# A change to a kernel

A Trainium2 kernel in raw Bass. Each change is traced through the code before it is run; then its result is given, and at the end why.

## The inputs

From the reference program:

~~~python
kernel_name = 'mk_gnn_preln_d2_gnn_r8_d6ea26'
~~~

The reference program's inputs, by name, type and shape:

~~~text
x: float32 [12500, 96]
src: int32 [400000]
dst: int32 [400000]
edge_attr_32: float32 [400000, 32]
edge_weight: float32 [400000]
L0_gnn_mW1: float32 [128, 96]
L0_gnn_mb1: float32 [96]
L0_gnn_mW2: float32 [96, 96]
L0_gnn_mb2: float32 [96]
L0_gnn_gW1: float32 [128, 96]
L0_gnn_gb1: float32 [96]
L0_gnn_gW2: float32 [96, 1]
L0_gnn_gb2: float32 [1]
L0_gnn_uW1: float32 [192, 96]
L0_gnn_ub1: float32 [96]
L0_gnn_uW2: float32 [96, 96]
L0_gnn_ub2: float32 [96]
L0_gnn_ln_g: float32 [96]
L0_gnn_ln_b: float32 [96]
L1_gnn_W0: float32 [96, 96]
L1_gnn_b0: float32 [96]
L1_gnn_W1: float32 [96, 96]
L1_gnn_b1: float32 [96]
L1_gnn_Wr0: float32 [96, 96]
L1_gnn_br0: float32 [96]
L1_gnn_Wr1: float32 [96, 96]
L1_gnn_br1: float32 [96]
~~~

## The kernel

This version passes the check below. Parts that the changes do not touch are left out, as marked.

~~~python
import contextlib
import concourse.bass as bass
import concourse.mybir as mybir
from concourse.alu_op_type import AluOpType as ALU
F32 = mybir.dt.float32
I32 = mybir.dt.int32
BF16 = mybir.dt.bfloat16
F16 = mybir.dt.float16
ACT = mybir.ActivationFunctionType
AX = mybir.AxisListType
N = 12500
E = 400000
D = 96
ED = 32
P = 128
EPS = 1e-5
TILES_PER_CHUNK = 7
CHUNK = P * TILES_PER_CHUNK
CHUNKS = -(-N // CHUNK)
NODES = CHUNKS * CHUNK
CF = TILES_PER_CHUNK * D
QUAD = 4
GROUP = 8
QUADS_PER_ITER = 4
GROUPS_PER_ITER = 2
TILES_PER_ITER = QUAD * QUADS_PER_ITER
ITERS = -(-E // (P * TILES_PER_ITER))
QUADS = ITERS * QUADS_PER_ITER
GROUPS = ITERS * GROUPS_PER_ITER
TILES = ITERS * TILES_PER_ITER
EDGES = TILES * P
WINDOW = 64
WINDOW_LOG2 = 6
ACC = NODES + WINDOW
GATE_ROW = D
DEG_ROW = D + 1
ACC_ROWS = D + 2
H2 = 2 * D
GB = GROUPS // 4
WEIGHT_LOADS = 17 + QUAD
# ... lines 41 to 46 stand in the diff
QUAD_SPARED = [min(QUAD - 1, max(0, PAD_TILES - QUAD * s)) for s in range(QUADS_PER_ITER)]
GROUP_SPARED = [min(GROUP - 1, max(0, PAD_TILES - GROUP * b)) for b in range(GROUPS_PER_ITER)]
HALF = CHUNK // 2
HALVES = 2 * CHUNKS
BLOCKS = CHUNKS * TILES_PER_CHUNK
FAN = 7
OCTET = 8
UNIT_QUADS = 18
SIDE = QUAD * UNIT_QUADS
UNITS = 20
SIDE_TILES = SIDE * UNITS
SIDE_QUADS = SIDE_TILES // QUAD
OCTETS = SIDE_TILES // OCTET
MAIN_TILES = TILES - SIDE_TILES
STEP_SIZE = (2, 3)
PAIR_GROUPS = sum(STEP_SIZE)
STEP_TILES = max(STEP_SIZE) * GROUP
UNIT_STEPS = 4
UNIT_GROUPS = UNIT_STEPS // 2 * PAIR_GROUPS
MAIN_GROUPS = MAIN_TILES // GROUP
LEAD_GROUPS = MAIN_GROUPS - UNITS * UNIT_GROUPS
LEAD_STEPS = 5
STEPS = LEAD_STEPS + UNIT_STEPS * UNITS
UNIT_SLOTS = [(k, slot) for k in range(LEAD_STEPS, LEAD_STEPS + UNIT_STEPS) for slot in range(STEP_SIZE[k % 2])]
STEPS_OF = [(STEPS + 1) // 2, STEPS // 2]
FANS = SIDE * FAN
QUAD_FANS = QUAD * FAN
HALF_BLOCKS = BLOCKS // 2
HALF_Z = HALF_BLOCKS * FAN
Z_PAD = HALF_Z + 1
SLOTS = 4
PIECES = 14
PIECE_BLOCKS = BLOCKS // PIECES
PIECE_Z = PIECE_BLOCKS * QUAD_FANS
HALF_PIECES = PIECES // 2
RING = 4
RING_TURNS = 2 * PIECES // RING
MIX_UNITS = HALVES // 2
MIX_AFTER = (2, 6)
MIX_STEPS_AT = (1, 3)
TANH_AFTER = (6, 12)
SEGMENT_AFTER = tuple(-(-(m + 1) * PIECES // UNIT_GROUPS) - 1 for m in range(UNIT_GROUPS))
ADD_PARTS = 6
ADD_PART = SIDE // ADD_PARTS
LATE_GROUPS = SIDE_TILES // GROUP
MASKED = MAIN_TILES - SIDE_TILES
PASSES = 2 * (N // WINDOW + 1)
NEVER = 1.0e6
ROUNDER = 12582912.0
CONV_SPARED = [min(GROUP - 1, max(0, PAD_TILES - GROUP * b)) for b in range(LEAD_GROUPS)]
SEG_CREDIT, ACC_CREDIT, SIDE_CREDIT = PAIR_GROUPS, PAIR_GROUPS, 1
BUILT_CREDIT, EVAC_CREDIT, EATEN_CREDIT, OUT_CREDIT = SLOTS, 1, RING, 2
SLICES = 5
SLICE = SIDE_TILES // SLICES
SLICE_ITERS = 3
BUILD_FROM = ITERS - OCTETS
PREP_STEPS = (18, 6, 8)
ALL_PREP = sum(PREP_STEPS)
UPD_ROWS = D + 3
def after(engine, semaphore, value):
    if not (isinstance(value, int) and value <= 0):
        engine.wait_ge(semaphore, value)
class Steps:
    def __init__(self, engine, semaphore, base):
        self.engine, self.semaphore, self.base, self.n = engine, semaphore, base, 0
    def did(self, instruction):
        self.n += 1
        return instruction.then_inc(self.semaphore, 1)
    def wait(self):
        self.engine.wait_ge(self.semaphore, self.base + self.n)
LN_CENTRE = 3
LN_STATS = 6
FIRST_READ = 4
FIRST_STEPS = FIRST_READ + 3
SRC_COPIES = 6
DEG_STEPS = 4
SECOND_X1 = 3
SECOND_CENTRED = SECOND_X1 + LN_CENTRE
SECOND_STEPS = SECOND_CENTRED + 2
COMB_READ = 1
COMB_STEPS = 2
def build(nc, io):
    ctx = contextlib.ExitStack()
    with ctx:
        def sb(name, shape, dt=F32):
            return ctx.enter_context(nc.sbuf_tensor(name, shape, dt))
        def ps(name, columns):
            return ctx.enter_context(nc.psum_tensor(name, [P, columns], F32))
        def sem(name):
            return ctx.enter_context(nc.semaphore(name))
# ... lines 137 to 140 left out
        src_table = dram("src_table", [CHUNKS, P, TILES_PER_CHUNK * H2])
# ... lines 142 to 152 left out
        src_rows = src_table.rearrange("c p (k f) -> (c p k) f", f=H2)
        conv_rows = [t.rearrange("c p (k f) -> (c p k) f", f=D) for t in conv_table]
        acc = sb("acc", [P, ACC])
        with contextlib.ExitStack() as edges_phase:
# ... lines 157 to 159 left out
            w_attr = sb_in(edges_phase, "w_attr", [P, QUAD * H2])
# ... lines 161 to 165 left out
        with contextlib.ExitStack() as source_phase:
            s_c0 = sb_in(source_phase, "s_c0", [P, TILES_PER_CHUNK * H2])
            w_src = sb_in(source_phase, "w_src", [D + 1, H2])
            centring = sb_in(source_phase, "centring", [D, D])
        with contextlib.ExitStack() as edges_phase:
            prod = sb_in(edges_phase, "prod", [P, QUAD, D])
            msg = [sb_in(edges_phase, f"msg{b}", [P, QUAD, ACC_ROWS]) for b in range(2)]
            hot = [sb_in(edges_phase, f"hot{b}", [P, QUAD, WINDOW]) for b in range(2)]
        with contextlib.ExitStack() as conv_phase:
            hot_own = [sb_in(conv_phase, f"conv_hot{b}", [P, GROUP * WINDOW]) for b in range(2)]
# ... lines 176 to 201 left out
        side_now = sb("side_now", [P, 5, OCTET])
        base_f = sb("base_f", [P, GROUPS])
        base_i = sb("base_i", [1, GROUPS], I32)
        first_base = sb("first_base", [P, GROUPS])
        rounds_i = sb("rounds_i", [P, 1], I32)
        rounds_f = sb("rounds_f", [P, 1])
        passes_i = sb("passes_i", [P, 1], I32)
        pass_f = sb("pass_f", [P, PASSES])
        pass_shift = sb("pass_shift", [P, PASSES])
        late_i = sb("late_i", [1, PASSES], I32)
        side_flag = sb("side_flag", [P, 1])
        side_ok = sb("side_ok", [P, SLICES])
        side_all = sb("side_all", [P, 4])
        iota_f = sb("iota_f", [P, WINDOW])
        iota_now = sb("iota_now", [P, WINDOW])
        iota_lo = sb("iota_lo", [P, P], BF16)
        iota_z = sb("iota_z", [P, 2 * Z_PAD], F16)
        dinv = sb("dinv", [P, CHUNKS * TILES_PER_CHUNK])
        ident = sb("ident", [P, P])
        ones = sb("ones", [P, P])
        zero = sb("zero", [P, 1])
        w2_mean = sb("w2_mean", [UPD_ROWS, 2])
        gate_w2 = sb("gate_w2", [P, D])
        gate_b2 = sb("gate_b2", [P, 1])
        gate_b2_half = sb("gate_b2_half", [P, 1])
        upd_top = sb("upd_top", [D, D])
        msg_upd = sb("msg_upd", [D + 1, D])
        upd_b1 = sb("upd_b1", [D, 1])
        upd_w2 = sb("upd_w2", [UPD_ROWS, D + 1])
        ln_g = sb("ln_g", [P, D])
        ln_b = sb("ln_b", [P, D])
        conv_w = [sb(f"conv_w{l}", [D, H2]) for l in range(2)]
        conv_b = [sb(f"conv_b{l}", [D, 1]) for l in range(2)]
        mix_b = [sb(f"mix_b{l}", [D, 1]) for l in range(2)]
        mix_b_half = [sb(f"mix_b_half{l}", [D, 1]) for l in range(2)]
        act_warm = sb("act_warm", [P, 1])
        x_c = [sb(f"x_c{p}", [P, CF]) for p in range(2)]
        buf_h = [sb(f"buf_h{p}", [P, CHUNK]) for p in range(2)]
        buf_b = [sb(f"buf_b{p}", [P, CHUNK]) for p in range(2)]
        hid_all = sb("hid", [P, QUADS_PER_ITER * QUAD * H2])
        s_c = [s_c0[:, :], hid_all[:, 0:TILES_PER_CHUNK * H2]]
        st = sb("st", [P, 12, TILES_PER_CHUNK])
        rstd = sb("rstd", [P, 3, TILES_PER_CHUNK])
        neg_half = sb("neg_half", [P, TILES_PER_CHUNK])
        h_c = [b[:, 0:CF] for b in buf_h]
        q_c = [buf_b[1][:, 0:CF], buf_q[:, :]]
        u_t = buf_b[0][0:UPD_ROWS, :]
        hc_c = [t_c[:, 0:CF], q_c[1]]
        centred_c = [b[:, 0:CF] for b in buf_b]
        scale_c = [b[0:D, :] for b in buf_h]
        add_c = [b[0:D, :] for b in buf_b]
        pre_c = [hid_all[0:D, CHUNK * p:CHUNK * (p + 1)] for p in range(2)]
        mix_s, dinv_c = buf_h[0][0:D, 0:HALF], buf_h[0][0:D, HALF:CHUNK]
        mix_a, mix_c = buf_b[0][0:D, 0:HALF], buf_b[0][0:D, HALF:CHUNK]
        tab_c = s_c0[:, 0:CF]
        src_ids = [sb(f"src_ids{b}", [P, GROUP], I32) for b in range(GROUPS_PER_ITER)]
        hid = [hid_all[:, QUAD * H2 * s:QUAD * H2 * (s + 1)].rearrange("p (t f) -> p t f", f=H2)
               for s in range(QUADS_PER_ITER)]
        logit = [b[:, CF:CF + QUAD] for b in buf_h]
        gate_t = [b[:, CF + QUAD:CF + 2 * QUAD] for b in buf_h]
        count_i = hid_all[:, QUAD * H2 * 3:QUAD * H2 * 3 + 2 * Z_PAD].bitcast(I32)
        rows_own = [hid_all[:, GROUP * D * b:GROUP * D * (b + 1)] for b in range(3)]
        rows_of = [[rows_own[0], rows_own[1]],
                   [feat_space[0][:, 0:GROUP * D], feat_space[1][:, 0:GROUP * D], rows_own[2]]]
        hots_of = [[hot_own[0][:, :], x_c[0][:, 0:GROUP * WINDOW]],
                   [hot_own[1][:, :], buf_h[1][:, 0:GROUP * WINDOW], buf_b[1][:, 0:GROUP * WINDOW]]]
        conv_g = [[t.rearrange("p (t f) -> p t f", f=D) for t in step] for step in rows_of]
        conv_s = [[t.rearrange("p (t w) -> p t w", w=WINDOW) for t in step] for step in hots_of]
        streams = hid_all[:, 3 * GROUP * D:]
        conv_ids = [streams[:, STEP_TILES * j:STEP_TILES * (j + 1)].bitcast(I32) for j in range(2)]
        conv_rel = [streams[:, STEP_TILES * j:STEP_TILES * (j + 1)] for j in range(2, 4)]
        conv_wt = [streams[:, STEP_TILES * j:STEP_TILES * (j + 1)] for j in range(4, 6)]
        side_base = streams[0:1, 6 * STEP_TILES:6 * STEP_TILES + SIDE].bitcast(I32)
        side_out = streams[0:D, 6 * STEP_TILES + SIDE:6 * STEP_TILES + SIDE + FANS]
        side_diag = prod[:, :, :].rearrange("p t f -> p (t f)")[:, 0:P]
        dst_f = setup_edges[:, 0:TILES]
        dst_i = dst_f.bitcast(I32)
        lim = setup_edges[:, TILES:TILES + 2 * GROUPS].rearrange("p (m g) -> p m g", m=2)
        span = sb("span", [GB, 2])
        top = sb("top", [P, 2])
# ... lines 282 to 291 stand in the diff
        side_ps = [px[0:D, 0:FANS], const[0:D, 0:FANS]]
        side_all_ps = px[:, 4 * D:4 * D + P]
        s_weights = sem("weights_in")
        s_edges = sem("edges_in")
        s_pool_const = sem("pool_const")
        s_setup = sem("setup_steps")
        s_setup_pe = sem("setup_pe")
        s_ready = sem("setup_ready")
        s_ones = sem("u_t_ones")
        s_w2 = sem("upd_w2_centred")
        s_bias = sem("bias_ready")
        s_x_in = [sem(f"x_in{p}") for p in range(2)]
        s_src = sem("src_stats")
        s_src_h = sem("src_h")
        s_src_pow = sem("src_pow")
        s_src_t = sem("src_transposed")
        s_src_ht = sem("src_ht")
        s_src_mm = sem("src_product")
        s_src_ev = sem("src_copied")
        s_h_out = [sem(f"h_out{p}") for p in range(2)]
        s_table_out = [sem(f"table_out{p}") for p in range(2)]
        s_ids = [sem(f"ids_in{b}") for b in range(GROUPS_PER_ITER)]
        s_attr = [sem(f"attr_in{b}") for b in range(GROUPS_PER_ITER)]
        s_gath = [sem(f"gathered{s}") for s in range(QUADS_PER_ITER)]
        s_attr_mm = sem("attr_product")
        s_added = sem("added")
        s_gelu = sem("gelu_done")
        s_prod = sem("gate_products")
        s_dotted = sem("gate_logits")
        s_tanh = sem("tanh_done")
        s_gcol = sem("gate_columns")
        s_gated = sem("gated")
        s_seg = sem("segment_sums")
        s_acc = sem("accumulated")
# ... lines 326 to 331 stand in the diff
        s_prep = sem("side_steps")
        s_prep_out = sem("side_rel_kept")
        s_pick = sem("side_picked")
        s_yz = sem("one_hots")
        s_built = sem("block_built")
        s_evac = sem("block_copied")
        s_block_out = [sem(f"blocks_kept{h}") for h in range(2)]
        s_feat_src = [sem(f"feat_src_out{p}") for p in range(2)]
        s_feat_in = [sem(f"feat_in{p}") for p in range(2)]
        s_feat_new = [sem(f"feat_new_out{p}") for p in range(2)]
        s_all = sem("side_checked")
        s_all_mm = sem("side_checks_spread")
        s_passes = sem("passes_ready")
        s_kept_out = [sem(f"hidden_kept{p}") for p in range(2)]
        s_passed = sem("passed")
        s_round = [sem(f"round{p}_open") for p in range(3)]
        s_acc0 = [sem(f"acc_zeroed{p}") for p in range(3)]
        s_up_in = [sem(f"upd_in{p}") for p in range(2)]
        s_up_u = sem("upd_hidden")
        s_up_g = sem("upd_gelu")
        s_up_mm = sem("upd_product")
        s_first = sem("upd_first_norm")
        s_first_pow = sem("upd_first_pow")
        s_deg = sem("upd_degrees")
        s_deg_pow = sem("upd_degree_pow")
        s_dinv = sem("upd_dinv")
        s_x_b = sem("upd_x_plus_b")
        s_second = sem("upd_second_norm")
        s_second_sq = sem("upd_second_squares")
        s_second_pow = sem("upd_second_pow")
        s_up_h = sem("upd_new_h")
        s_up_t = sem("upd_transposed")
        s_up_ht = sem("upd_ht")
        s_x1_out = sem("x1_out")
        s_dinv_out = sem("dinv_out")
        tb = [{k: sem(f"table{l}_{k}") for k in ("mm", "scaled", "out")} for l in range(2)]
        cv = [{k: sem(f"conv{l}_{k}") for k in
               ("hot", "weighted", "seg", "acc", "shift",
                "base", "eaten", "out", "added")} for l in range(2)]
        s_conv_ids = [sem(f"conv_ids{j}_in") for j in range(2)]
        s_conv_edges = [sem(f"conv_edges{j}_in") for j in range(2)]
        s_rows = [[sem(f"conv_rows{j}{slot}") for slot in range(STEP_SIZE[j])] for j in range(2)]
        s_chain = sem("side_chain")
        s_ring = [sem(f"ring{i}_in") for i in range(RING)]
        mx = {k: sem(f"mix_{k}") for k in ("in", "gate", "tanh", "steps", "done", "out")}
        cb = [{k: sem(f"comb{l}_{k}") for k in ("in0", "in1", "steps", "kept")} for l in range(2)]
        s_x1_in = [sem(f"x1_in{p}") for p in range(2)]
        s_out_t = sem("out_transposed")
        s_final = sem("out_steps")
        s_out = sem("out_stored")
        block = ctx.enter_context(nc.Block())
        def tiles(ap, f=D):
            return ap.rearrange("p (k f) -> p k f", f=f)
        def per_node(ap):
            return ap.unsqueeze(2).to_broadcast([P, TILES_PER_CHUNK, D])
        def per_feature(ap, k=TILES_PER_CHUNK):
            return ap.unsqueeze(1).to_broadcast([P, k, D])
        def chunk(t, c):
            return t[bass.ds(c, 1), :, :].rearrange("o p f -> (o p) f")
        def columns(t, c, rows):
            return t[0:rows, bass.ds(c * CHUNK, CHUNK)]
        def half_columns(t, c, i, rows):
            return t[0:rows, bass.ds(c * CHUNK + i * HALF, HALF)]
        def by_tile(ap):
            return ap.rearrange("r (p k) -> r k p", k=TILES_PER_CHUNK)
        def tile_cols(t, k, rows):
            return t[0:rows, k * P:(k + 1) * P]
        def node_cols(t, k, rows):
            return by_tile(t[0:rows, :])[:, k, :]
        def halves(ap):
            return ap[0:D, :].rearrange("r (b n) -> r b n", b=2)[:, :, 0:HALF]
        def split(ap):
            return ap.rearrange("r (b n) -> r b n", b=2)
        def table_slot(k):
            if k < 4:
                return pb[:, 512 * (k // 2) + H2 * (k % 2):512 * (k // 2) + H2 * (k % 2 + 1)]
            return sg[(k - 4) // 2][:, H2 * (k % 2):H2 * (k % 2 + 1)]
        TABLE_SLOTS = [(pb[:, 0:2 * H2], 0, 2), (pb[:, 512:512 + 2 * H2], 2, 2),
                       (sg[0][:, 0:2 * H2], 4, 2), (sg[1][:, 0:H2], 6, 1)]
        out_ps = [sg, table_ps]
        NODE_SLOTS = [(0, 4), (4, 3)]
        def rows_ps(l, p):
            return sg if l == 1 and p == 1 else table_ps
# ... lines 415 to 442 left out
        def load_rounds(eng):
            return eng.value_load(rounds_i[0:1, 0:1], min_val=1, max_val=N // WINDOW + 1)
# ... lines 445 to 487 left out
        def transposes(src):
            for k in range(TILES_PER_CHUNK):
                last = nc.tensor.transpose(pa[0:D, 512 * (k // 4) + P * (k % 4):512 * (k // 4) + P * (k % 4 + 1)],
# ... lines 491 to 493 left out
        def _(sp):
# ... lines 495 to 502 left out
            for name, t in (("gate_w2", gate_w2), ("gate_b2", gate_b2), ("ln_g", ln_g), ("ln_b", ln_b)):
# ... lines 504 to 506 left out
            for t in range(QUAD):
                sp.dma_start(w_attr[ED * t:ED * (t + 1), H2 * t:H2 * (t + 1)], io["w_attr"]).then_inc(s_weights, 16)
            sp.wait_ge(s_ready, 1)
            rounds = load_rounds(sp)
            def table(c, p):
                sp.wait_ge(s_src_ht, 4 * c + 4)
# ... lines 513 to 708 left out
        def _(pool):
            do = Steps(pool, s_pool_const, 0)
            for fill in (lambda: pool.memset(w_attr[:, :], 0.0),
# ... lines 712 to 715 left out
                         lambda: pool.iota(count_i, pattern=[[1, 2 * Z_PAD]], base=0, channel_multiplier=0),
# ... lines 717 to 766 left out
            def update(c, p, pair):
# ... lines 768 to 772 left out
                pool.tensor_copy(columns(acc, c, D), zero[0:D, :].to_broadcast([D, CHUNK])).then_inc(s_acc0[1], 1)
# ... lines 774 to 781 left out
            for l in range(2):
# ... lines 783 to 811 left out
                if l == 0:
                    wait_apart(pool, s_round[1], passes + 1)
                    pool.sem_inc(s_round[2], 1)
                    with pool.Fori(0, CHUNKS) as c:
                        pool.wait_ge(cb[0]["steps"], COMB_STEPS * c + COMB_READ)
                        pool.tensor_copy(columns(acc, c, D), zero[0:D, :].to_broadcast([D, CHUNK])).then_inc(s_acc0[2], 1)
        @block.tensor
        def _(pe):
# ... lines 820 to 824 left out
            for m, bank in ((0, pa), (1, pb)):
# ... lines 826 to 830 left out
            nc.tensor.matmul(sg[0][:, 0:GB], ones[0:GB, :], diag[:, 4, :], start=True, stop=True)
            for q in range(4):
                last = nc.tensor.matmul(sg[1][:, GB * q:GB * (q + 1)], ones[0:GB, :], diag[:, q, :],
# ... lines 834 to 836 left out
            def products(c, p):
                pe.wait_ge(s_src_ht, 4 * c + 2)
# ... lines 839 to 845 left out
            def source(c, p, pair):
                pe.wait_ge(s_src_h, c + 1)
                after(pe, s_src_ht, 4 * c)
# ... lines 849 to 855 left out
            def attr_product(n, s, free):
# ... lines 857 to 860 left out
                for h in range(2):
                    last = nc.tensor.matmul(
                        attr_ps[s % 2][:, 512 * h:512 * h + 2 * H2], attr[s // 2][:, P * (s % 2):P * (s % 2 + 1)],
                        w_attr[:, 2 * H2 * h:2 * H2 * (h + 1)], start=True, stop=True)
                last.then_inc(s_attr_mm, 1)
            def build_block(t, nb):
                y, z = y_s[t % SLOTS], z_s[t % SLOTS]
                pe.wait_ge(s_yz, nb * OCTET + (t + 1))
                pe.wait_ge(s_evac, nb * OCTET + (t + EVAC_CREDIT))
                for h in range(2):
                    for k in range(3):
                        op = nc.tensor.matmul(bd[:, 512 * h:512 * h + HALF_Z], y[:, k, :],
                                              z[:, Z_PAD * h:Z_PAD * h + HALF_Z], start=(k == 0), stop=(k == 2))
                op.then_inc(s_built, 1)
            def edges(it, n, first, last, build):
# ... lines 876 to 878 left out
                for s in range(QUADS_PER_ITER):
# ... lines 880 to 888 left out
                    for t in range(QUAD):
                        op = nc.tensor.matmul(sg[s // 2][0:ACC_ROWS, 0:WINDOW], msg[s % 2][:, t, :],
# ... lines 891 to 916 left out
            def update(c, p, pair):
# ... lines 918 to 920 left out
                for k in range(TILES_PER_CHUNK):
                    last = nc.tensor.matmul(node_slot(sg, k, D + 1), node_cols(u_t, k, UPD_ROWS), upd_w2[:, :],
# ... lines 923 to 939 left out
            for l in range(2):
                pe.wait_ge(tb[l]["scaled"], 2 * CHUNKS)
                def segment(k, j, m, slot, n0, u=0, s=cv[l]):
# ... lines 943 to 946 left out
                    for t in range(GROUP):
                        op = nc.tensor.matmul(sg[j][0:D, WINDOW * slot:WINDOW * (slot + 1)], conv_g[j][slot][:, t, :],
# ... lines 949 to 962 left out
                def mix_products(h, m=mx, l=l):
                    pe.wait_ge(m["in"], h * 32 + 32)
                    pe.wait_ge(m["done"], h + 1)
                    nc.tensor.matmul(gate_ps, conv_w[l][:, D:H2], feat_half[:, :], start=True, stop=True)
# ... lines 967 to 1004 left out
        def _(act):
# ... lines 1006 to 1014 left out
            def copy_transposed(c, p, pair, semaphore, kept):
                for k0, k1 in ((0, 4), (4, TILES_PER_CHUNK)):
                    nc.scalar.activation(h_t[p][0:D, P * k0:P * k1], pa[0:D, P * k0:P * k1], ACT.Copy).then_inc(semaphore, 1)
                after(act, kept[p], 16 * pair)
                for k0, k1 in ((0, 4), (4, TILES_PER_CHUNK)):
                    nc.scalar.activation(by_tile(feat_c[p][:, :])[:, k0:k1, :],
                                         pa[0:D, P * k0:P * k1].rearrange("r (k p) -> r k p", p=P),
                                         ACT.Copy).then_inc(semaphore, 1)
            def evacuate(c, p, pair):
                after(act, s_table_out[p], 16 * pair)
                after(act, s_h_out[p], 16 * pair)
                copies = [(s_c[p][:, H2 * k:H2 * (k + m)], bank) for bank, k, m in TABLE_SLOTS]
# ... lines 1027 to 1030 left out
            def source(c, p, pair):
                act.wait_ge(s_src_t, c + 1)
                after(act, s_src_mm, SRC_COPIES * (c - 1))
                copy_transposed(c, p, pair, s_src_ht, s_feat_src)
# ... lines 1035 to 1057 left out
            def keep_block(t, nb):
# ... lines 1059 to 1062 left out
                nc.scalar.activation(
                    blocks[h][:, :, FAN * t4:FAN * (t4 + 1)].rearrange("p (h b) d -> p h b d", h=2),
                    bd[:, :].rearrange("p (h z) -> p h z", h=2)[:, :, 0:HALF_Z].rearrange(
# ... lines 1066 to 1183 left out
        def _(dve):
# ... lines 1185 to 1213 left out
                if not is_at(c, 0):
                    new_source(c - 1, 1 - p)
            do = Steps(dve, s_setup, 0)
            dve.wait_ge(s_edges, 16)
            do.did(v.tensor_copy(rel[:, :], dst_i))
            do.wait()
            by_group = rel[:, :].rearrange("p (g t) -> p g t", t=GROUP)
            do.did(v.tensor_reduce(lim[:, 0, :], by_group, AX.X, ALU.min))
            do.did(v.tensor_reduce(lim[:, 1, :], by_group, AX.X, ALU.max))
            padded = rel[:, 0:PAD_GROUPS * GROUP]
            masked = dst_f[:, 0:PAD_GROUPS * GROUP]
            do.did(v.scalar_tensor_tensor(out=masked, in0=padded, scalar=float(N), in1=padded,
                                          op0=ALU.is_lt, op1=ALU.mult))
            do.wait()
            do.did(v.tensor_reduce(lim[:, 1, 0:PAD_GROUPS], masked.rearrange("p (g t) -> p g t", t=GROUP),
                                   AX.X, ALU.max))
            source(0, 0, 0)
            dve.wait_ge(s_setup_pe, 2)
            do.did(v.tensor_reduce(lim_g[:, 0, :], pa[0:GB, 0:512].rearrange("g (q p) -> g q p", p=P), AX.X, ALU.min))
            do.did(v.tensor_reduce(lim_g[:, 1, :], pb[0:GB, 0:512].rearrange("g (q p) -> g q p", p=P), AX.X, ALU.max))
            do.wait()
            do.did(v.tensor_tensor(lim_g[:, 2, :], lim_g[:, 1, :], lim_g[:, 0, :], ALU.subtract))
            do.wait()
            do.did(v.tensor_reduce(span[:, 0:1], lim_g[:, 2, :], AX.X, ALU.max))
            dve.wait_ge(s_pool_const, POOL_CONSTANTS)
            for q in range(4):
                do.did(v.tensor_scalar(diag[:, q, :], ident[0:GB, 0:GB], lim_g[:, 0, q:q + 1], None, ALU.mult))
            do.wait()
            do.did(v.tensor_scalar(diag[:, 4, :], ident[0:GB, 0:GB], span[:, 0:1], None, ALU.mult))
            dve.wait_ge(s_setup_pe, 3)
            do.did(v.tensor_reduce(top[:, 0:1], sg[0][:, 0:GB], AX.X, ALU.max))
            do.did(v.tensor_copy(first_base[:, :], sg[1][:, 0:GROUPS]))
            do.wait()
            do.did(v.tensor_scalar(top[:, 1:2], top[:, 0:1], 0.0, None, ALU.max))
            do.wait()
            do.did(v.tensor_copy(top_i[:, 0:1], top[:, 1:2]))
            do.wait()
            do.did(v.tensor_scalar(top_i[:, 1:2], top_i[:, 0:1], WINDOW_LOG2, None, ALU.arith_shift_right))
            do.wait()
            do.did(v.tensor_scalar(rounds_i[:, :], top_i[:, 1:2], 1, None, ALU.add))
            do.did(v.tensor_scalar(centring[:, :], ident[0:D, 0:D], -1.0 / D, None, ALU.add))
            dve.wait_ge(s_weights, 16 * WEIGHT_LOADS)
            do.wait()
            assert do.n == SETUP_STEPS
            dve.sem_inc(s_ready, 1)
            over_chunks(dve, source, begin=1)
            new_source(CHUNKS - 1, (CHUNKS - 1) % 2)
            def add_window(it, n, g, rows, first, s_sum, sums, s_done):
                start = dve.value_load(base_i[0:1, bass.ds(it * GROUPS_PER_ITER + g, 1)], min_val=0, max_val=NODES)
                window = acc[0:rows, bass.ds(start, WINDOW)]
                if not first:
                    dve.wait_ge(s_done, GROUPS_PER_ITER * n + g)
                dve.wait_ge(s_sum, sums)
                v.tensor_tensor(window, window, sg[g][0:rows, 0:WINDOW], ALU.add).then_inc(s_done, 1)
            def place_windows(do, slots, shift, flag):
                do.did(v.tensor_scalar(slots, iota_f[:, :], shift, None, ALU.add))
                do.did(v.tensor_scalar(base_f[:, :], first_base[:, :], shift, float(N), ALU.add, ALU.min))
                if flag is not None:
                    do.did(v.tensor_scalar(side_flag[:, :], flag, 0.0, None, ALU.is_equal))
                do.wait()
                do.did(v.tensor_copy(base_i[:, :], base_f[0:1, :]))
                do.wait()
            do = Steps(dve, s_counts, 0)
            do.did(v.tensor_copy(iota_f[:, :], count_i[:, 0:WINDOW]))
            do.did(v.tensor_copy(iota_lo[:, :], count_i[:, 0:P]))
            do.did(v.tensor_scalar(pass_f[:, :], count_i[:, 0:PASSES], float(WINDOW), None, ALU.mult))
            for h in range(2):
                do.did(v.tensor_copy(iota_z[:, Z_PAD * h:Z_PAD * h + HALF_Z], count_i[:, HALF_Z * h:HALF_Z * (h + 1)]))
                do.did(v.tensor_copy(iota_z[:, Z_PAD * (h + 1) - 1:Z_PAD * (h + 1)], count_i[:, 2 * Z_PAD - 1:2 * Z_PAD]))
            assert do.n == COUNT_COPIES
            do.wait()
            dve.wait_ge(s_ready, 1)
            rounds = load_rounds(dve)
            v.tensor_tensor(by_group, by_group, first_base[:, :].unsqueeze(2).to_broadcast([P, GROUPS, GROUP]),
                            ALU.subtract).then_inc(s_window, 1)
            dve.wait_ge(s_window, 1)
            v.tensor_reduce(w2_mean[:, 0:1], upd_w2[:, 0:D], AX.X, ALU.add).then_inc(s_w2, 1)
            dve.wait_ge(s_w2, 1)
            v.tensor_scalar(w2_mean[:, 1:2], w2_mean[:, 0:1], -1.0 / D, None, ALU.mult).then_inc(s_w2, 1)
            dve.wait_ge(s_w2, 2)
# ... lines 1294 to 1300 stand in the diff
                i = QUADS_PER_ITER * n + s
                dve.wait_ge(s_gath[s], gathered(it, QUAD, QUAD_SPARED[s]))
                dve.wait_ge(s_attr_mm, i + 1)
                pair = hid[s][:, :, :].rearrange("p (b t) f -> p b (t f)", b=2)
                v.tensor_tensor(pair, attr_ps[s % 2][:, :].rearrange("p (b c) -> p b c", b=2)[:, :, 0:2 * H2], pair,
                                ALU.add).then_inc(s_added, 1)
            def dot(n, s, first):
                i = QUADS_PER_ITER * n + s
                dve.wait_ge(s_gelu, i + 1)
                if not first:
                    dve.wait_ge(s_dotted, i)
                v.tensor_tensor(prod[:, :, :], hid[s][:, :, D:H2],
                                gate_w2_now.unsqueeze(1).to_broadcast([P, QUAD, D]), ALU.mult).then_inc(s_prod, 1)
                dve.wait_ge(s_prod, i + 1)
                v.tensor_reduce(logit[s % 2][:, :], prod[:, :, :], AX.X, ALU.add).then_inc(s_dotted, 1)
            def gate(it, n, s, free):
                i = QUADS_PER_ITER * n + s
                m = msg[s % 2]
                if free:
                    dve.wait_ge(s_seg, i - 1)
                v.tensor_tensor(hot[s % 2][:, :, :], iota.unsqueeze(1).to_broadcast([P, QUAD, WINDOW]),
                                dst_quad(it, s), ALU.is_equal)
                v.tensor_copy(m[:, :, DEG_ROW], weight[:, bass.ds(it * TILES_PER_ITER + QUAD * s, QUAD)])
                dve.wait_ge(s_tanh, i + 1)
                v.tensor_scalar(m[:, :, GATE_ROW], gate_t[s % 2][:, :], 0.5, 0.5, ALU.mult, ALU.add).then_inc(s_gcol, 1)
            def pick_sides(o, nb):
                v.tensor_copy(side_now[:, :, :], side_res[:, :, bass.ds(o * OCTET, OCTET)]).then_inc(s_pick, 1)
            def spread_sides(s, nb):
                t0 = 2 * s
                if s == 0:
                    dve.wait_ge(s_pick, nb + 1)
# ... lines 1332 to 1342 stand in the diff
                if build:
                    pick_sides(*build)
                if first:
                    add(it, n, 0)
                    add(it, n, 1)
                    dot(n, 0, True)
                for s in range(QUADS_PER_ITER):
                    gate(it, n, s, not (first and s < 2))
                    if build:
                        spread_sides(s, build[1])
                    if s + 1 < QUADS_PER_ITER:
                        dot(n, s + 1, False)
                    elif not last:
                        dot(n + 1, 0, False)
                    if s + 2 < QUADS_PER_ITER:
                        add(it, n, s + 2)
                    elif not last:
                        add(it + 1, n + 1, s + 2 - QUADS_PER_ITER)
                    if s == 0 and not first:
                        window_sum(it - 1, n - 1, 1, False)
                    if s == 2:
                        window_sum(it, n, 0, first)
                if last:
                    window_sum(it, n, 1, False)
            def edges_start(r):
                place_windows(Steps(dve, s_shift, r * 3), iota, pass_f[:, bass.ds(r, 1)], None)
                wait_apart(dve, s_round[0], r + 1)
            src_f, dst_e, base_e, q_a, q_b, k_a, low, dl, ok, rest, k_b, c_a = (t[:, :] for t in prep)
            def side_part(f, c):
                return side_res[:, f, bass.ds(c * SLICE, SLICE)]
            def prep_steps(done, part):
                return Steps(dve, s_prep, done * ALL_PREP + sum(PREP_STEPS[0:part]))
            def side_sources(c, done):
                do = prep_steps(done, 0)
                cols = bass.ds(MAIN_TILES + c * SLICE, SLICE)
                w_out = [side_part(1 + k, c) for k in range(3)]
                dve.wait_ge(s_prep_in, done * 48 + 48)
                dve.wait_ge(s_prep_out, done * 16 + 16)
                do.did(v.tensor_copy(src_f, prep_i[0][:, :]))
                do.did(v.tensor_copy(dst_e, prep_i[1][:, :]))
                do.did(v.tensor_copy(base_e, prep_i[2][:, :]))
                do.did(v.tensor_copy(prep_b[0][:, :], weight[:, cols]))
                do.wait()
                do.did(v.tensor_scalar(q_a, src_f, 0.25, 1.0 / TILES_PER_CHUNK, ALU.add, ALU.mult))
                do.did(v.tensor_tensor(dl, dst_e, base_e, ALU.subtract))
                do.did(v.tensor_copy(w_out[0], prep_b[0][:, :]))
                do.wait()
                do.did(v.tensor_scalar(q_a, q_a, ROUNDER, None, ALU.add))
                do.did(v.tensor_scalar(low, dl, 0.0, None, ALU.is_ge))
                do.did(v.tensor_tensor(rest, weight[:, cols], w_out[0], ALU.subtract))
                do.wait()
                do.did(v.tensor_scalar(q_a, q_a, -ROUNDER, None, ALU.add))
                do.did(v.scalar_tensor_tensor(out=ok, in0=dl, scalar=float(FAN), in1=low, op0=ALU.is_lt, op1=ALU.mult))
                do.did(v.tensor_copy(prep_b[1][:, :], rest))
                do.wait()
                do.did(v.scalar_tensor_tensor(out=k_a, in0=q_a, scalar=-float(TILES_PER_CHUNK), in1=src_f,
                                              op0=ALU.mult, op1=ALU.add))
                do.did(v.scalar_tensor_tensor(out=prep_rel[:, :], in0=ok, scalar=NEVER, in1=rel[:, cols],
                                              op0=ALU.mult, op1=ALU.add))
                do.did(v.tensor_copy(w_out[1], prep_b[1][:, :]))
                do.wait()
                do.did(v.tensor_scalar(low, k_a, 0.0, None, ALU.is_lt))
                do.did(v.tensor_tensor(w_out[2], rest, w_out[1], ALU.subtract))
                assert do.n == PREP_STEPS[0]
            def side_blocks(c, done):
                do = prep_steps(done, 1)
                do.wait()
                do.did(v.tensor_tensor(q_b, q_a, low, ALU.subtract))
                do.did(v.scalar_tensor_tensor(out=k_b, in0=low, scalar=float(TILES_PER_CHUNK), in1=k_a,
                                              op0=ALU.mult, op1=ALU.add))
                do.did(v.tensor_reduce(side_ok[:, bass.ds(c, 1)], ok, AX.X, ALU.min))
                do.wait()
                do.did(v.tensor_scalar(c_a, q_b, 0.5, 1.0 / P, ALU.add, ALU.mult))
                do.wait()
                do.did(v.tensor_scalar(c_a, c_a, ROUNDER, None, ALU.add))
                do.wait()
                do.did(v.tensor_scalar(c_a, c_a, -ROUNDER, None, ALU.add))
                assert do.n == PREP_STEPS[1]
            def side_places(c, done):
                do = prep_steps(done, 2)
# ... lines 1423 to 1450 left out
            do.did(v.tensor_scalar(side_all[:, 3:4], rounds_f[:, :], float(WINDOW), None, ALU.mult))
# ... lines 1452 to 1467 left out
            def scale_table(c, p, l):
                dve.wait_ge(tb[l]["mm"], c + 1)
                dve.wait_ge(s_dinv, c + 1)
                for bank, (k, m) in zip(rows_ps(l, p), NODE_SLOTS):
                    v.tensor_tensor(tiles(table_chunk(c, k, m)), tiles(bank[:, 0:D * m]),
                                    dinv_of(c, k, m).unsqueeze(2).to_broadcast([P, m, D]),
                                    ALU.mult).then_inc(tb[l]["scaled"], 1)
            def first_norm(c, p, pair):
# ... lines 1476 to 1481 left out
                slots = [(tiles(bank[:, 0:(D + 1) * m], D + 1), k, k + m) for bank, (k, m) in zip(sg, NODE_SLOTS)]
# ... lines 1483 to 1538 left out
            for l in range(2):
# ... lines 1540 to 1543 left out
                def spread_group(n, j, slot, s=cv[l]):
                    dve.wait_ge(s["seg"], n + (SEG_CREDIT - PAIR_GROUPS + 1))
                    cols = slice(GROUP * slot, GROUP * (slot + 1))
                    v.tensor_tensor(conv_s[j][slot], iota_now[:, :].unsqueeze(1).to_broadcast([P, GROUP, WINDOW]),
                                    conv_rel[j][:, cols].unsqueeze(2).to_broadcast([P, GROUP, WINDOW]),
                                    ALU.is_equal).then_inc(s["hot"], 1)
                    dve.wait_ge(s["hot"], n + 1)
                    v.tensor_tensor(conv_s[j][slot], conv_s[j][slot],
                                    conv_wt[j][:, cols].unsqueeze(2).to_broadcast([P, GROUP, WINDOW]),
# ... lines 1553 to 1557 left out
                def add_group(k, j, slot, n0, late, chained, u=0, s=cv[l]):
                    g = group_of(k, slot, u)
                    start = dve.value_load(base_i[0:1, bass.ds(late * LATE_GROUPS + g, 1)], min_val=0, max_val=NODES)
                    window = acc[0:D, bass.ds(start, WINDOW)]
# ... lines 1562 to 1564 left out
                    v.tensor_tensor(window, window, sg[j][0:D, WINDOW * slot:WINDOW * (slot + 1)],
# ... lines 1566 to 1617 left out
                with dve.Fori(0, passes) as p:
                    late = dve.value_load(late_i[0:1, bass.ds(p, 1)], min_val=0, max_val=1)
                    place_windows(Steps(dve, cv[l]["shift"], p * 4), iota_now[:, :], pass_shift[:, bass.ds(p, 1)],
# ... lines 1621 to 1675 left out
def kernel(x, src, dst, edge_attr_32, edge_weight, **w):
# ... lines 1677 to 1690 left out
    arrays = {
# ... lines 1692 to 1707 left out
        "gate_w2": row(g("gW2")),
# ... lines 1709 to 1726 left out
~~~

## The check

Each version is built for the chip and then run in the instruction-level simulator with its race detector on. The run must end, and the outputs must be finite and agree with the reference within bounds. A version can fail by a data race, a semaphore race, a deadlock, NaN or inf, wrong values, a read of memory that it has not written, or a refusal by the build. The simulator fills memory that was never written with NaN and refuses most reads of bytes that still belong to an earlier tile.

## Change 1, to the kernel above

~~~diff
--- before.py
+++ after.py
@@ -41,6 +41,7 @@
 SETUP_STEPS = 21
 POOL_CONSTANTS = 12
 COUNT_COPIES = 7
+CONSTANT_COPIES = 3
 MIX_STEPS = 6
 PAD_TILES = (EDGES - E) // P
 PAD_GROUPS = -(-(EDGES - E) // (P * GROUP))
@@ -282,10 +283,14 @@
         top_i = sb("top_i", [P, 2], I32)
         pa = ps("pa", 1024)
         pb = ps("pb", 1024)
-        sg = [ps("sg0", 512), ps("sg1", 512)]
+        sg_all = ps("sg", 1024)
+        sg = [sg_all[:, 0:512], sg_all[:, 512:1024]]
         bd = ps("bd", 1024)
         px, const = bd[:, 0:512], bd[:, 512:1024]
-        iota, gate_w2_now = iota_now[:, :], gate_w2[:, :]
+        z_at, w_at, lo_at = WINDOW, WINDOW + HALF_Z, 2 * H2
+        counts_z = sg_all[:, :].rearrange("p (h z) -> p h z", h=2)[:, :, z_at:z_at + HALF_Z]
+        counts_lo = pa[:, lo_at:lo_at + P]
+        iota, gate_w2_now = sg[1][:, w_at:w_at + WINDOW], sg[0][:, w_at:w_at + D]
         attr_ps = [pa, pb]
         table_ps = [px[:, 0:4 * D], const[:, WINDOW + D:WINDOW + 4 * D]]
         gate_ps, own_ps = pa[0:D, 0:HALF], pa[0:D, 512:512 + HALF]
@@ -326,6 +331,7 @@
         s_shift = sem("windows_moved")
         s_window = sem("windows_ready")
         s_counts = sem("counts_copied")
+        s_spread = sem("constants_in_psum")
         s_never = sem("never_filled")
         s_rel_out = sem("rel_kept")
         s_prep_in = sem("side_edges_in")
@@ -1294,7 +1300,12 @@
             v.tensor_tensor(upd_w2[:, 0:D], upd_w2[:, 0:D], w2_mean[:, 1:2].to_broadcast([UPD_ROWS, D]),
                             ALU.add).then_inc(s_w2, 1)
             dve.wait_ge(s_acc0[0], 1)
+            dve.wait_ge(s_src_ht, 4 * CHUNKS)
             dve.wait_ge(s_src_ev, SRC_COPIES * CHUNKS)
+            v.tensor_copy(counts_lo, iota_lo[:, :]).then_inc(s_spread, 1)
+            v.tensor_copy(counts_z, iota_z[:, :].rearrange("p (h z) -> p h z", h=2)[:, :, 0:HALF_Z]).then_inc(s_spread, 1)
+            v.tensor_copy(gate_w2_now, gate_w2[:, :]).then_inc(s_spread, 1)
+            dve.wait_ge(s_spread, CONSTANT_COPIES)
             def dst_quad(it, s):
                 return rel[:, bass.ds(it * TILES_PER_ITER + QUAD * s, QUAD)].unsqueeze(2).to_broadcast([P, QUAD, WINDOW])
             def add(it, n, s):
@@ -1332,11 +1343,12 @@
                 dve.wait_ge(s_built, nb * OCTET + (t0 + 2 + BUILT_CREDIT - SLOTS))
                 for t in (t0, t0 + 1):
                     y, z = y_s[t % SLOTS], z_s[t % SLOTS]
-                    v.tensor_scalar(z[:, :], iota_z[:, :], side_now[:, 4, t:t + 1], None, ALU.is_equal)
-                    for k in range(3):
-                        op = v.tensor_scalar(y[:, k, :], iota_lo[:, :], side_now[:, 0, t:t + 1], side_now[:, 1 + k, t:t + 1],
-                                             ALU.is_equal, ALU.mult)
-                    op.then_inc(s_yz, 1)
+                    v.tensor_scalar(z[:, :].rearrange("p (h z) -> p h z", h=2)[:, :, 0:HALF_Z], counts_z,
+                                    side_now[:, 4, t:t + 1], None, ALU.is_equal)
+                    v.scalar_tensor_tensor(out=y[:, :, :], in0=counts_lo.unsqueeze(1).to_broadcast([P, 3, P]),
+                                           scalar=side_now[:, 0, t:t + 1],
+                                           in1=side_now[:, 1:4, t].unsqueeze(2).to_broadcast([P, 3, P]),
+                                           op0=ALU.is_equal, op1=ALU.mult).then_inc(s_yz, 1)
             def window_sum(it, n, g, first):
                 add_window(it, n, g, ACC_ROWS, first, s_seg, QUADS_PER_ITER * n + 2 * g + 2, s_acc)
             def edges(it, n, first, last, build):
~~~

### Trace

1. Hunks, in order.
- `CONSTANT_COPIES = 3`: a new constant.
- PSUM: `sg0` and `sg1` become one `sg_all` of 1024 columns with two slices. New views: `counts_z` (both sg banks), `counts_lo` (first bank of `pa`), `iota` (`sg[1]`), `gate_w2_now` (`sg[0]`).
- New semaphore `s_spread`.
- DVE setup: a wait on `s_src_ht`, three copies into PSUM, then a wait for 3.
- `spread_sides`: `z` is compared from PSUM without its pad column, and `y` is made by one `scalar_tensor_tensor` instead of three `tensor_scalar`.

2. Sizes. CHUNK = 896, CHUNKS = 14, BLOCKS = 98, HALF_BLOCKS = 49, HALF_Z = 343, Z_PAD = 344. So `z_at` = 64, `w_at` = 407, `lo_at` = 384. `counts_z` covers columns 64..406 of each sg bank. `iota` is `sg[1]` 407..470. `gate_w2_now` is `sg[0]` 407..502. `counts_lo` is `pa` 384..511. No view leaves its bank or overlaps another. PSUM totals pa 2 + pb 2 + sg 2 + bd 2 = 8 banks, the same as before.

3. Do the `sg` slices still serve the old users? They write `sg[0][:, 0:GB]`, `sg[s // 2][0:ACC_ROWS, 0:WINDOW]` and `bank[:, 0:(D + 1) * m]`. Slicing a slice already happens with `table_ps`, which passes through the same `rows_ps`. The forms are consistent.

4. Who used these bytes before the copies? Source transposes fill `pa` 0..511, so `counts_lo` overlaps them. ACT reads them with four `s_src_ht` increments per chunk, and the new `dve.wait_ge(s_src_ht, 4 * CHUNKS)` waits for 56, the last one. Table products lie in `sg[0]` 0..383 and `sg[1]` 0..191. ACT empties those and `dve.wait_ge(s_src_ev, SRC_COPIES * CHUNKS)` waits for 84. The setup reads of `sg` are DVE's own and finished before `s_ready`. Old readers are closed by these two waits.

5. Are the sources ready? `iota_lo` and `iota_z` are written in the `s_counts` steps, with `do.wait()` after `assert do.n == COUNT_COPIES`. `gate_w2` is a weight load, covered by `dve.wait_ge(s_weights, 16 * WEIGHT_LOADS)`. The copies take fp16, bf16 and fp32 to fp32 PSUM words, which VectorE may write. Indices up to 685 in fp16 and 127 in bf16 are exact. Three increments reach 3, once, outside any loop, so `s_spread` has one meaning.

6. Who writes `iota` now? `edges_start` calls `place_windows(..., iota, ...)`, writing fp32 into `sg[1]` before each round's `gate`. `do.wait()` follows it. The conv passes name `iota_now[:, :]` directly for writing and reading, so SBUF `iota_now` is still written where it is read. `gate_w2_now` is read only in `dot`, after the copy.

7. Can an edge-phase matmul overwrite a constant? `attr_product` writes `pa` 0..383 and 512..895 (2*H2 = 384), and `counts_lo` begins at 384. Segment sums write columns 0..63 of `sg`, and `counts_z` begins at 64. Build blocks write only `bd`. Every segment group starts with cleared bits over its 2 KiB bank. The Trainium skill's PSUM page says that `first_mm` clears bits and not data, so the DVE-written constants stay readable. They are never accumulated onto. No bytes are lost.

8. Later phases: update matmuls put 97*4 = 388 columns into `sg[0]`, over `counts_z`. Is DVE done? The constants are read in the edge rounds only. The update consumes `acc`, whose last `window_sum` is behind the last `spread_sides` on DVE's queue and increments `s_acc`. The exact PE waits of the update are left out, but its `acc` input depends on that last addition.

9. `z` by hand, t = 0: output is `z` as (h=2, 344) cut to 343, input is `counts_z` (2, 343) with row step 512, scalar `side_now[:, 4, 0]`. Columns 0..342 hold 0..342 and the second half 343..685, as `iota_z` did. The pad columns 343 and 687 of `z` are now never written. Is that a read of unwritten memory? The matmul takes `z[:, Z_PAD * h:Z_PAD * h + HALF_Z]`, that is 0..342 and 344..686. The pad stays outside.

10. `y` by hand: out [P, 3, 128]; in0 is `counts_lo` repeated 3 times; in1 is `side_now[:, 1:4, t]` spread over 128. The result is (lo == side0) * side_(1+k), the old product. In1 and the pointer scalar are in SBUF and in0 is in PSUM, so there is only one PSUM tensor input. All start at partition 0. In `gate`, `iota` is PSUM and `dst_quad` SBUF; in `dot`, `hid` is SBUF. Each is within the one-PSUM-input rule. In `add_window`, `acc` is SBUF and `sg` PSUM, unchanged. No GpSimd use of the new views is printed.

11. Count of `s_yz`: one increment per t on the last instruction before, and one on the `scalar_tensor_tensor` now. PE waits `nb * OCTET + (t + 1)`, so nb = 0, t = 0 needs 1, t = 7 needs 8, and nb = 1, t = 0 needs 9. The `z` write is earlier on the in-order DVE queue, as before. Slot reuse is held by `dve.wait_ge(s_built, nb * OCTET + (t0 + 2 + BUILT_CREDIT - SLOTS))`: t0 = 0 needs t0 + 2 = 2 of a count credited with 4, and the last pair t0 = 6 needs 8. The protocol is untouched.

12. Bank sharing. Iteration n, s = 0: after `gate`, DVE runs `spread_sides`, reading both sg banks and `pa`'s first bank, then `dot(n, 1)`, reading `sg[0]` 407..502. PE may meanwhile run segment sums into `sg[0]` 0..63 or an attribute product into `pa` 0..383. Nothing orders them. The skill's PSUM page warns that a TensorE write and a VectorE read in one bank and quadrant in one cycle raise `PSUM_COLLISION`, even at disjoint columns. On silicon this is a real hazard.

13. Does the check see it as a race? The bytes are disjoint everywhere, so a byte-range detector finds none. The passing conv phase bears on a bank-range detector: `sg[j][0:D, WINDOW * slot:...]` holds 2 or 3 slots in one bank, with credits counted per group (`ACC_CREDIT` = 5) and `spread_group` waiting for one group's `seg`. That layout suggests PE on slot 1 while DVE adds slot 0 of the same bank. The waits of `add_group` and `segment` are left out, so this is an indication only.

14. Deadlock: the new waits on `s_src_ht` and `s_src_ev` concern source work that DVE has already fed through `new_source(CHUNKS - 1, ...)`. `s_spread` is raised by DVE's own preceding copies. No cycle arises.

15. Weighing: every byte, count and value closes. The riskiest access is the constants in banks that PE writes. Its bytes are closed by `lo_at = 2 * H2` and `z_at = WINDOW`. The open risk is a bank-wide conflict report (B). The forecast is a pass, with that reservation.

Verdict before the run: it passes the check (chance of passing: 69 in 100).

### Result

The version failed with a data race.

~~~text
PsumBankConflict: PSUM bank conflict (core 0): PE WRITE(pa) and the earlier DVE WRITE(pa) both use PSUM bank 0, partitions 0-31, and nothing orders them: the earlier instruction is DVE instruction #131 and engine PE is only synchronized with DVE instructions through #126.
Prior Instruction I-11020 : DVE TensorCopy wait:S[src_copied]>=84 out=[dt.float32@pa_set+384:[[1024, 128], [1, 128]]] in=[dt.bfloat16@iota_lo_set:[[128, 128], [1, 128]]]  update:S[constants_in_psum]++1
Current Instruction I-4687 :  PE Matmult wait:S[attr_in0]>=R[PE_tmp_4684] out=[dt.float32@pa_set:[[1024, 128], [1, 384]]] in=[dt.float32@w_attr_set:[[768, 128], [1, 384]], dt.float32@attr0_set:[[256, 128], [1, 128]]] start_tensor_calc=True stop_tensor_calc=True tile_size=(128, 128) tile_position=(0, 0) 
~~~

## Trying a fix

Step 12 found this fault, and step 13 wrongly discounted it. The message gives the setup case: DVE's copy to `pa+384` (I-11020) and PE's 384-column matmul at `pa` (I-4687) share bank 0; PE is synchronized only through DVE instruction #126, not #131. `sg` shares the slip.

~~~diff
--- before.py
+++ after.py
@@ -42,5 +42,4 @@
 POOL_CONSTANTS = 12
 COUNT_COPIES = 7
-CONSTANT_COPIES = 3
 MIX_STEPS = 6
 PAD_TILES = (EDGES - E) // P
@@ -288,8 +287,9 @@
         bd = ps("bd", 1024)
         px, const = bd[:, 0:512], bd[:, 512:1024]
-        z_at, w_at, lo_at = WINDOW, WINDOW + HALF_Z, 2 * H2
-        counts_z = sg_all[:, :].rearrange("p (h z) -> p h z", h=2)[:, :, z_at:z_at + HALF_Z]
-        counts_lo = pa[:, lo_at:lo_at + P]
-        iota, gate_w2_now = sg[1][:, w_at:w_at + WINDOW], sg[0][:, w_at:w_at + D]
+        counts_z = iota_z[:, :].rearrange("p (h z) -> p h z", h=2)[:, :, 0:HALF_Z]
+        counts_lo = iota_lo[:, :]
+        iota, gate_w2_now = sg[1][:, WINDOW:2 * WINDOW], gate_w2[:, :]
+        iota_first = sg[0][:, WINDOW:2 * WINDOW]
+        iota_of = [iota_first, iota, iota, iota_first]
         attr_ps = [pa, pb]
         table_ps = [px[:, 0:4 * D], const[:, WINDOW + D:WINDOW + 4 * D]]
@@ -332,5 +332,4 @@
         s_window = sem("windows_ready")
         s_counts = sem("counts_copied")
-        s_spread = sem("constants_in_psum")
         s_never = sem("never_filled")
         s_rel_out = sem("rel_kept")
@@ -1301,10 +1300,5 @@
                             ALU.add).then_inc(s_w2, 1)
             dve.wait_ge(s_acc0[0], 1)
-            dve.wait_ge(s_src_ht, 4 * CHUNKS)
             dve.wait_ge(s_src_ev, SRC_COPIES * CHUNKS)
-            v.tensor_copy(counts_lo, iota_lo[:, :]).then_inc(s_spread, 1)
-            v.tensor_copy(counts_z, iota_z[:, :].rearrange("p (h z) -> p h z", h=2)[:, :, 0:HALF_Z]).then_inc(s_spread, 1)
-            v.tensor_copy(gate_w2_now, gate_w2[:, :]).then_inc(s_spread, 1)
-            dve.wait_ge(s_spread, CONSTANT_COPIES)
             def dst_quad(it, s):
                 return rel[:, bass.ds(it * TILES_PER_ITER + QUAD * s, QUAD)].unsqueeze(2).to_broadcast([P, QUAD, WINDOW])
@@ -1330,5 +1324,5 @@
                 if free:
                     dve.wait_ge(s_seg, i - 1)
-                v.tensor_tensor(hot[s % 2][:, :, :], iota.unsqueeze(1).to_broadcast([P, QUAD, WINDOW]),
+                v.tensor_tensor(hot[s % 2][:, :, :], iota_of[s].unsqueeze(1).to_broadcast([P, QUAD, WINDOW]),
                                 dst_quad(it, s), ALU.is_equal)
                 v.tensor_copy(m[:, :, DEG_ROW], weight[:, bass.ds(it * TILES_PER_ITER + QUAD * s, QUAD)])
@@ -1378,4 +1372,5 @@
                     window_sum(it, n, 1, False)
             def edges_start(r):
+                v.tensor_scalar(iota_first, iota_f[:, :], pass_f[:, bass.ds(r, 1)], None, ALU.add)
                 place_windows(Steps(dve, s_shift, r * 3), iota, pass_f[:, bass.ds(r, 1)], None)
                 wait_apart(dve, s_round[0], r + 1)
~~~

The block constants and gate weights return to SBUF; the single-instruction `y` and the pad-free `z` stay. `iota` stays in PSUM, once per `sg` bank. Waiting for `i - 1` segments leaves only segment `i - 1` possibly running; quads 0 and 3 read `sg[0]`, quads 1 and 2 `sg[1]`, always the other bank. The extra write precedes counted steps, so `s_shift` keeps three. Left-out PE waits and the `y` form are the main risks. Chance of passing: 77 in 100.

The patched version passed the check.

The run confirms the patch, which was not run on a chip: the conflict is cured without a new wait. It gives up three of the four PSUM constants; the fused `y`, the pad-free `z` and `iota`, now one copy per `sg` bank, stay. The forecast's `i - 1` wait is skipped under `if free` in a round's first two quads, where segment 0 at most can be running in that round. That each segment follows its `gate` rests on left-out PE waits.

## Why change 1 failed

Two engines that use one PSUM bank in the same 32-partition quadrant must be ordered, whatever their columns; the Trainium skill's PSUM page states this. It also says that a colliding VectorE write is mostly dropped and that the run ends with status 1004, so on a chip an overlap could damage `counts_lo` (not run). Before the change these constants were read from SBUF, so their columns could not meet TensorE's writes.

The trace in hindsight. Step 12 found the rule and the missing order: "Nothing orders them. ... On silicon this is a real hazard." Step 13 then weighed it down, supposing that a byte-range detector would find nothing and leaning on a conv layout whose waits it had not seen. A printed layout with unseen waits is no evidence that unordered sharing is allowed.

Step 4 is also incomplete. It closed the copies against old readers and never asked about the next PE writer of the bank. `s_spread` appears in no printed PE wait. Step 7 did name `attr_product` as a later writer, but it compared columns only. Its "No bytes are lost" does not follow, because a colliding VectorE write is mostly dropped even at disjoint columns.

Step 12 omits the read of `iota` in `sg[1]` by `gate`, which shares a bank with the segment sums in the same way. Step 6 checked only its writer. The constant reads in `pa` and `sg` were likely further conflicts. The patched version keeps only the `iota` read in `sg`, and each quad takes the copy in the bank that the previous quad's segment does not write.

Step 14 calls the wait on `s_src_ev` new, but the diff shows it as an unchanged line; this has no bearing on the fault.

To carry over. When data move into spare columns of a PSUM bank that another engine uses, list every access of the whole bank by each engine, later writers included. For each pair from two engines in the same 32-partition quadrant, find what orders it, directly or through other waits. Disjoint columns close only the question of overwritten data.
